# A change to a kernel

A Trainium2 kernel in Tile. Each change is traced through the code before it is run; then its result is given, and at the end why.

## The inputs

The reference program's inputs, by name, type and shape:

~~~text
L0_attn_x: float32 [16, 512, 128]
L0_attn_qkv_w: float32 [384, 128]
L0_attn_qkv_b: float32 [384]
L0_attn_proj_w: float32 [128, 128]
L0_attn_proj_b: float32 [128]
L0_ffn_router_w: float32 [160, 128]
L0_ffn_expert_bias: float32 [160]
L0_ffn_w_gate: float32 [160, 64, 128]
L0_ffn_w_down: float32 [160, 128, 64]
L0_ffn_w_gate_shared: float32 [64, 128]
L0_ffn_w_down_shared: float32 [128, 64]
L0_c: float32 [16, 128]
L0_wmod: float32 [128, 768]
~~~

## The kernel

This version passes the check below. Parts that the changes do not touch are left out, as marked.

~~~python
from contextlib import ExitStack
from itertools import chain
from types import SimpleNamespace
import concourse.bass as bass
import concourse.tile as tile
from concourse import mybir
from concourse._compat import with_exitstack
FP = mybir.dt.float32
BF = mybir.dt.bfloat16
I32 = mybir.dt.int32
AF = mybir.ActivationFunctionType
ALU = mybir.AluOpType
AX = mybir.AxisListType
PSUM = bass.MemoryType.PSUM
SA, CA, GA, SB, CB, GB = range(6)
NB = 16
S = 512
D = 128
P = 128
NBLK = S // P
H = 16
HD = 8
HP = 32
NG = H * HP // P
E = 160
I = 64
NC = E * I // P
NGR = 4
GB_ = NB // NGR
TB = GB_ * NBLK
TOPK = 8
NK = TOPK * TB + NC - 1
FAR = 1e30
TINY = 1e-30
EPS = 1e-5
TOPK_EPS = 1e-9
ROUTED = 2.5
SCALE = HD ** -0.5
OFF = [sum(S - P * a for a in range(i)) for i in range(NBLK + 1)]
@with_exitstack
def block_kernel(ctx: ExitStack, tc: tile.TileContext, t: dict, out: bass.AP):
    nc = tc.nc
    const = ctx.enter_context(tc.tile_pool(name="const", bufs=1))
    stats = ctx.enter_context(tc.tile_pool(name="stats", bufs=4))
    early = ExitStack()
    early_pool = early.enter_context(tc.tile_pool(name="early", bufs=1))
    def load(name, shape, dt=FP, rows=False, pool=const):
        dst = pool.tile(shape, dt, tag=name, name=name)
        nc.sync.dma_start(out=dst, in_=t[name].partition_broadcast(P) if rows else t[name])
        return dst
    x = const.tile([P, NB * NBLK, D], FP, tag="x", name="x")
    def load_x(eng, b):
        eng.dma_start(
            out=x[:, b * NBLK : (b + 1) * NBLK, :],
            in_=t["x"][b].rearrange("(n p) d -> p n d", p=P),
        )
    load_x(nc.gpsimd, 0)
    cT = load("cT", [D, NB])
    wmod = load("wmod", [D, 6 * D], pool=early_pool)
    c = SimpleNamespace(
        ident=load("ident", [P, P]),
        wqkv=load("wqkvT", [D, 3 * D], pool=early_pool),
        bqkv=load("bqkv", [P, 3 * D], rows=True, pool=early_pool),
        cos=load("cos", [P, NBLK, HD], pool=early_pool),
        sin=load("sin", [P, NBLK, HD], pool=early_pool),
        mask_q=load("mask_q", [P, P], pool=early_pool),
        mask_k=load("mask_k", [P, P], pool=early_pool),
    )
    for b in range(1, NB):
        load_x(nc.sync if b % 2 else nc.gpsimd, b)
    c.wproj = load("wprojT", [D, D], pool=early_pool)
    c.bproj = load("bproj", [D, 1])
    c.wrout = load("wroutT", [D, E])
    c.bias_e = load("bias_e", [P, E], rows=True)
    c.wgs = load("wgsT", [D, I])
    c.wds = load("wdsT", [I, D])
    c.bias_p = load("bias_p", [NC, 2])
    c.onesb = load("onesb", [P, P], BF)
    c.ones = load("ones", [P, 1])
    c.earlier = load("earlier", [P, P], BF)
    c.pairs = load("pairs", [NC, 2, NC])
    c.spread = load("spread", [NC, 2, E])
    c.blocks = load("blocks", [P, NK])
    c.slots = load("slots", [P, NK])
    c.wg = const.tile([D, NC, P + 2], FP, tag="wg", name="wg")
# ... lines 86 to 90 left out
    zeros = early_pool.tile([P, 1, D], FP, tag="zeros", name="zeros")
    nc.gpsimd.memset(zeros, 0.0)
    for rows in xg:
# ... lines 94 to 96 left out
    eps = const.tile([P, 1], FP, tag="eps", name="eps")
    nc.vector.memset(eps, EPS)
    mod = const.tile([D, 6, NB], FP, tag="mod", name="mod")
    with tc.tile_pool(name="pmod", bufs=1, space=PSUM) as pp, tc.tile_pool(
        name="smod", bufs=1
    ) as sp:
        sc = sp.tile([D, NB], FP)
        nc.scalar.activation(sc, cT, AF.Silu)
        pm = pp.tile([D, 6, NB], FP)
# ... lines 106 to 112 left out
        for k in (GA, GB):
            g = mod[:, k, :]
            sign = sp.tile([D, NB], FP)
            nc.vector.tensor_scalar(sign, g, 0.0, 2.0, ALU.is_ge, ALU.mult)
            nc.vector.tensor_scalar(sign, sign, 1.0, None, ALU.subtract)
            mag = sp.tile([D, NB], FP)
# ... lines 119 to 122 left out
    stat1 = const.tile([P, NB * NBLK, 2], FP, tag="stat1", name="stat1")
    stat2 = const.tile([P, NB * NBLK, 2], FP, tag="stat2", name="stat2")
    def moments(stat, n):
        six = stats.tile([P, 6], FP, tag="six", name="six")
        nc.vector.bn_stats(six, x[:, n, :])
        nc.vector.bn_aggr(stat[:, n, :], six)
    def invert(stat, sl):
        nc.scalar.activation(stat[:, sl, 1], stat[:, sl, 1], AF.Sqrt, bias=eps)
        nc.vector.reciprocal(stat[:, sl, 1], stat[:, sl, 1])
    def normalized(pool, stat, n):
        xn = pool.tile([P, D], FP, tag="xn", name="xn", bufs=4)
        nc.vector.tensor_scalar(
            xn, x[:, n, :], stat[:, n, 0:1], stat[:, n, 1:2], ALU.subtract, ALU.mult
        )
        return xn
    def first_statistics(blocks):
        for n in range(blocks.start, blocks.stop):
            moments(stat1, n)
        invert(stat1, blocks)
    first_statistics(slice(0, NBLK))
    attention(tc, c, x, mod, (stat1, stat2), (first_statistics, moments, normalized))
    early.close()
    invert(stat2, slice(0, NB * NBLK))
    experts(tc, c, t, x, mod, stat2, (xg, yg), out)
def drain(steps):
    for _ in steps:
        pass
def attention(tc, c, x, mod, statistics, normalization):
# ... lines 151 to 153 left out
    with ExitStack() as ctx:
        sb = ctx.enter_context(tc.tile_pool(name="attn", bufs=2))
        pads = ctx.enter_context(tc.tile_pool(name="pads", bufs=1))
        ps = ctx.enter_context(tc.tile_pool(name="attn_ps", bufs=1, space=PSUM))
        def bank2():
            return ps.tile([P, 2, S], FP, tag="s", name="s", bufs=3)
        kpad = pads.tile([P, NBLK, H, HP], FP, tag="kpad", name="kpad")
        qpads = [
            pads.tile([P, NBLK, H, HP], FP, tag=f"qpad{i}", name=f"qpad{i}") for i in range(2)
        ]
        vpads = [
            pads.tile([P, NBLK, H, HP], FP, tag=f"vpad{i}", name=f"vpad{i}") for i in range(2)
        ]
        for n, pad in enumerate((kpad, qpads[0], vpads[0], qpads[1], vpads[1])):
            (nc.gpsimd if n % 2 else nc.vector).memset(pad, 0.0)
        for pad in (kpad, *vpads):
            nc.gpsimd.memset(pad[:, :, :, HD : HD + 1], 1.0)
        def masked(sc, mask):
            nc.vector.tensor_tensor(sc, sc, mask.unsqueeze(1).broadcast_to([P, 2, P]), ALU.add)
        kTs, qTs = {}, {}
        def prepare(b):
            n0 = b * NBLK
            xns = [normalized(sb, stat1, n0 + j) for j in range(NBLK)]
            yield
            pt = bank2()
            for j in range(NBLK):
                nc.tensor.transpose(pt[:, 0, j * P : (j + 1) * P], xns[j], c.ident)
            hT = sb.tile([D, S], FP, tag="hT", name="hT")
            nc.vector.tensor_scalar(
                hT, pt[:, 0, :], mod[:, CA, b : b + 1], mod[:, SA, b : b + 1], ALU.mult, ALU.add
            )
            yield
            qpad, v = qpads[b % 2], vpads[b % 2]
            for half in range(2):
                js = slice(2 * half, 2 * half + 2)
                pq = bank2()
                for jj in range(2):
                    j = 2 * half + jj
                    nc.tensor.matmul(
                        pq[:, jj, 0 : 3 * D],
                        lhsT=hT[:, j * P : (j + 1) * P],
                        rhs=c.wqkv,
# ... lines 196 to 198 left out
                qk = sb.tile([P, 2, 2 * H, HD], FP, tag="qk", name="qk")
                nc.vector.tensor_tensor(
                    qk.rearrange("p j h d -> p j (h d)"),
                    pq[:, :, 0 : 2 * D],
                    c.bqkv[:, 0 : 2 * D].unsqueeze(1).broadcast_to([P, 2, 2 * D]),
                    ALU.add,
                )
                nc.vector.tensor_tensor(
                    v[:, js, :, 0:HD],
                    pq[:, :, 2 * D : 3 * D].rearrange("p j (h d) -> p j h d", d=HD),
                    c.bqkv[:, 2 * D : 3 * D]
                    .rearrange("p (h d) -> p h d", d=HD)
                    .unsqueeze(1)
                    .broadcast_to([P, 2, H, HD]),
                    ALU.add,
                )
                yield
                ra = sb.tile([P, 2, 2 * H, HD], FP, tag="ra", name="ra", bufs=1)
                rb = sb.tile([P, 2, 2 * H, HD], FP, tag="rb", name="rb", bufs=1)
                nc.gpsimd.tensor_tensor(
                    ra, qk, c.cos[:, js, :].unsqueeze(2).broadcast_to([P, 2, 2 * H, HD]), ALU.mult
                )
                lo, hi = slice(0, HD // 2), slice(HD // 2, HD)
                for to, of in ((lo, hi), (hi, lo)):
                    nc.vector.tensor_tensor(
                        rb[:, :, :, to],
                        qk[:, :, :, of],
                        c.sin[:, js, to].unsqueeze(2).broadcast_to([P, 2, 2 * H, HD // 2]),
                        ALU.mult,
                    )
                nc.vector.tensor_tensor(
                    qpad[:, js, :, 0:HD], ra[:, :, 0:H, :], rb[:, :, 0:H, :], ALU.add
                )
                nc.gpsimd.tensor_tensor(
                    kpad[:, js, :, 0:HD], ra[:, :, H:, :], rb[:, :, H:, :], ALU.add
                )
                yield
            for g in range(NG):
                kT = kTs[b, g] = sb.tile([P, S], FP, tag="kT", name="kT", bufs=6)
                qT = qTs[b, g] = sb.tile([P, S], FP, tag="qT", name="qT", bufs=5)
                pt = bank2()
                for side, pad in ((0, kpad), (1, qpad)):
                    for j in range(NBLK):
                        nc.tensor.transpose(
                            pt[:, side, j * P : (j + 1) * P],
                            pad[:, j, 4 * g : 4 * g + 4, :].rearrange("p h d -> p (h d)"),
                            c.ident,
                        )
                nc.scalar.copy(kT, pt[:, 0, :])
                nc.vector.tensor_copy(qT, pt[:, 1, :])
                yield
        def maxima(b, g):
            kT, qT, qpad = kTs[b, g], qTs[b, g], qpads[b % 2]
            for j in range(NBLK):
                n = P * (j + 1)
                for pr in range(2):
                    sc = bank2()
                    for a in range(2):
                        r = HP * (2 * pr + a)
                        nc.tensor.matmul(
                            sc[:, a, 0:n],
                            lhsT=qT[r : r + HD, j * P : (j + 1) * P],
                            rhs=kT[r : r + HD, 0:n],
                            start=True,
                            stop=True,
                        )
                    masked(sc[:, :, n - P : n], c.mask_q)
                    h = 4 * g + 2 * pr
                    nc.vector.tensor_reduce(
                        qpad[:, j, h : h + 2, HD], sc[:, :, 0:n], AX.X, ALU.max, negate=True
                    )
        def shifted(b, g):
            pt = bank2()
            for j in range(NBLK):
                nc.tensor.transpose(
                    pt[:, 0, j * P : (j + 1) * P],
                    qpads[b % 2][:, j, 4 * g : 4 * g + 4, :].rearrange("p h d -> p (h d)"),
                    c.ident,
                )
            qm = sb.tile([P, S], FP, tag="qm", name="qm")
            nc.scalar.copy(qm, pt[:, 0, :])
            return qm
        def exponentials(b, g, pr, qm):
            kT = kTs[b, g]
            pT = sb.tile([P, 2, OFF[NBLK]], FP, tag="pT", name="pT")
            for i in range(NBLK):
                n = S - P * i
                sc = bank2()
                for a in range(2):
                    r = HP * (2 * pr + a)
                    nc.tensor.matmul(
                        sc[:, a, 0:n],
                        lhsT=kT[r : r + HD + 1, i * P : (i + 1) * P],
                        rhs=qm[r : r + HD + 1, i * P : S],
                        start=True,
                        stop=True,
                    )
                masked(sc[:, :, 0:P], c.mask_k)
                nc.scalar.activation(
                    pT[:, :, OFF[i] : OFF[i] + n], sc[:, :, 0:n], AF.Exp, scale=SCALE
                )
            return pT
        def weighted(b, g, pr, pT, av):
            v = vpads[b % 2]
            for i in range(NBLK):
                for a in range(2):
                    r = 2 * pr + a
                    nc.tensor.matmul(
                        av[HP * r : HP * (r + 1), i * P : S],
                        lhsT=v[:, i, 4 * g + r, :],
                        rhs=pT[:, a, OFF[i] : OFF[i + 1]],
                        start=(i == 0),
                        stop=(i == NBLK - 1),
                    )
        def collect(g, av, att):
            avs = sb.tile([P, S], FP, tag="avs", name="avs")
            nc.scalar.copy(avs, av)
            yield
            pt = bank2()
            for j in range(NBLK):
                nc.tensor.transpose(
                    pt[:, 0, j * P : (j + 1) * P], avs[:, j * P : (j + 1) * P], c.ident
                )
            wide = pt[:, 0, :].rearrange("p (j h d) -> p j h d", j=NBLK, d=HP)
            rs = sb.tile([P, NBLK, P // HP], FP, tag="rs", name="rs")
            nc.vector.reciprocal(rs, wide[:, :, :, HD])
            n = HD * P // HP
            nc.vector.tensor_tensor(
                att[:, :, g * n : (g + 1) * n].rearrange("p j (h d) -> p j h d", d=HD),
                wide[:, :, :, 0:HD],
                rs.unsqueeze(3).broadcast_to([P, NBLK, P // HP, HD]),
                ALU.mult,
            )
            yield
        def project(b, att):
            n0 = b * NBLK
            pt = bank2()
            for j in range(NBLK):
                nc.tensor.transpose(pt[:, 0, j * P : (j + 1) * P], att[:, j, :], c.ident)
            aT = sb.tile([D, S], FP, tag="aT", name="aT")
            nc.scalar.copy(aT, pt[:, 0, :])
            yield
            py = bank2()
            nc.tensor.matmul(py[:, 0, :], lhsT=c.wproj, rhs=aT, start=True, stop=True)
            yT = sb.tile([D, S], FP, tag="yT", name="yT")
            nc.vector.tensor_scalar(
                yT, py[:, 0, :], c.bproj, mod[:, GA, b : b + 1], ALU.add, ALU.mult
            )
            yield
            pt = bank2()
            for j in range(NBLK):
                nc.tensor.transpose(
                    pt[:, 0, j * P : (j + 1) * P], yT[:, j * P : (j + 1) * P], c.ident
                )
            xb = x[:, n0 : n0 + NBLK, :]
            nc.vector.tensor_tensor(
                xb, xb, pt[:, 0, :].rearrange("p (j d) -> p j d", d=D), ALU.add
            )
            for j in range(NBLK):
                moments(stat2, n0 + j)
            yield
        drain(prepare(0))
        first_statistics(slice(NBLK, NB * NBLK))
        ending = iter(())
        for b in range(NB):
            coming = prepare(b + 1) if b + 1 < NB else iter(())
            att = sb.tile([P, NBLK, D], FP, tag="att", name="att")
            maxima(b, 0)
            for g in range(NG):
                qm = shifted(b, g)
                if g + 1 < NG:
                    maxima(b, g + 1)
                next(ending, None)
                av = ps.tile([P, S], FP, tag="av", name="av", bufs=2)
                last = None
                for pr in range(2):
                    pT = exponentials(b, g, pr, qm)
                    if last is not None:
                        weighted(b, g, *last, av)
                    last = (pr, pT)
                    next(ending, None)
                    next(coming, None)
                weighted(b, g, *last, av)
                next(coming, None)
                ended = collect(g, av, att)
                next(ended)
                ending = chain(ending, ended)
            drain(coming)
            ending = chain(ending, project(b, att))
        drain(ending)
def experts(tc, c, t, x, mod, stat2, slots, out):
    nc = tc.nc
    with ExitStack() as ctx:
        wp = ctx.enter_context(tc.tile_pool(name="moew", bufs=1))
        gp = ctx.enter_context(tc.tile_pool(name="group", bufs=2))
        sb = ctx.enter_context(tc.tile_pool(name="moe", bufs=2))
        ps = ctx.enter_context(tc.tile_pool(name="moe_ps", bufs=2, space=PSUM))
        def bank(shape=None, dt=FP):
            return ps.tile(shape or [P, S], dt, tag="m", name="m", bufs=4)
        wd = wp.tile([P, NC, D], FP, tag="wd", name="wd")
        for k in range(8):
            sl = slice(k * NC // 8, (k + 1) * NC // 8)
            nc.sync.dma_start(out=wd[:, sl, :], in_=t["wdT"][:, sl, :])
        class Group:
            def __init__(self, g):
                self.g = g
                self.h = gp.tile([P, TB, D], FP, tag="h", name="h")
                self.gate = gp.tile([P, GB_, D], FP, tag="gate", name="gate", bufs=3)
                self.scale = gp.tile([P, TB], FP, tag="scale", name="scale", bufs=3)
                self.idx = gp.tile([P, TB, 8], I32, tag="idx", name="idx", bufs=3)
                self.shift = gp.tile([P, NK, 2], FP, tag="shift", name="shift")
                self.pid = gp.tile([1, NK], I32, tag="pid", name="pid")
                self.m = gp.tile([P, TB, E], BF, tag="m", name="m", bufs=1)
                self.before = gp.tile([P, TB + 1, E], BF, tag="before", name="before", bufs=1)
                self.xg, self.yg = (pair[g % 2] for pair in slots)
        def route(gr, i):
# ... lines 415 to 427 left out
            row = sb.tile([P, 2, D], FP, tag="row", name="row")
# ... lines 429 to 446 left out
            hT = sb.tile([D, S], FP, tag="hT", name="hT", bufs=1)
            nc.scalar.copy(hT, pt)
            yield
            prob = sb.tile([P, NBLK, E], FP, tag="prob", name="prob", bufs=1)
# ... lines 451 to 469 left out
            top = sb.tile([P, NBLK, 8], FP, tag="top", name="top")
# ... lines 471 to 495 left out
            us = sb.tile([I, S], FP, tag="sh", name="us", bufs=1)
# ... lines 497 to 508 left out
            sh = sb.tile([P, NBLK, D], FP, tag="sh", name="sh", bufs=1)
# ... lines 510 to 518 left out
        def place(gr):
# ... lines 520 to 529 left out
            num = gp.tile([NC, 6], FP, tag="num", name="num", bufs=1)
            whole = gp.tile([NC, 1], I32, tag="whole", name="whole", bufs=1)
# ... lines 532 to 545 left out
            edge = gp.tile([NC, 2], FP, tag="edge", name="edge", bufs=1)
# ... lines 547 to 560 left out
            first = gp.tile([P, E], FP, tag="first", name="first", bufs=1)
            nc.vector.tensor_scalar(first, pb, 1.0, None, ALU.add)
            yield
            ended = gp.tile([NC, NK], FP, tag="ended", name="ended", bufs=1)
            nc.vector.tensor_scalar(ended, c.blocks[:NC, :], edge[:, 1:2], None, ALU.is_ge)
            of = gp.tile([NC, NK], FP, tag="of", name="of", bufs=1)
# ... lines 567 to 572 left out
            lim = gp.tile([P, 2, NK], FP, tag="lim", name="lim", bufs=1)
# ... lines 574 to 596 left out
            for u in range(TB // 2):
# ... lines 598 to 608 left out
                key = sb.tile([P, 2, E], FP, tag="key", name="key", bufs=1)
# ... lines 610 to 613 left out
                eight = sb.tile([P, 2, 8], FP, tag="eight", name="eight")
# ... lines 615 to 635 left out
        NQ = (NK + 3) // 4
        class Quad:
            def __init__(self, gr, q):
                self.gr, self.q = gr, q
                self.n = min(4, NK - 4 * q)
                self.w = self.n * P
                self.rows = slice(4 * q * P, (4 * q + self.n) * P)
            def load(self):
                self.xs = sb.tile([P, 4, D], FP, tag="xs", name="xs", bufs=3)
                nc.sync.dma_start(
                    out=self.xs[:, : self.n, :],
                    in_=self.gr.xg[self.rows, :].rearrange("(n p) d -> p n d", p=P),
                )
            def turn(self):
# ... lines 650 to 659 left out
                self.xT = sb.tile([P, S], FP, tag="xT", name="xT")
                nc.vector.tensor_copy(self.xT[:, : self.w], pt[:, : self.w])
            def up(self):
                n = self.n
                pu = ps.tile([P, 4, 256], FP, tag="u", name="u", bufs=2)
# ... lines 665 to 672 left out
                z = sb.tile([P, 4, 2], FP, tag="z", name="z", bufs=3)
                zi = sb.tile([P, 4, 2], FP, tag="zi", name="zi", bufs=3)
# ... lines 675 to 681 left out
                self.u = sb.tile([P, 4, P + 2], FP, tag="su", name="su")
# ... lines 683 to 689 left out
            def back(self):
                pt = bank()
                for j in range(self.n):
                    nc.tensor.transpose(pt[:, j * P : (j + 1) * P], self.u[:, j, 0:P], c.ident)
                self.hT = sb.tile([P, S], FP, tag="hwT", name="hwT")
                nc.scalar.copy(self.hT[:, : self.w], pt[:, : self.w])
            def down(self):
# ... lines 697 to 705 left out
                y = sb.tile([P, 4, D], FP, tag="y", name="y")
# ... lines 707 to 711 left out
        def combine(gr, i):
            b = gr.g * GB_ + i
            n0, t0 = b * NBLK, i * NBLK
            o = sb.tile([P, NBLK, D], FP, tag="o", name="o", bufs=1)
            for j in range(NBLK):
                got = sb.tile([P, 8, D], FP, tag="got", name="got")
# ... lines 718 to 727 left out
                s = sb.tile([P, D], FP, tag="s", name="s")
# ... lines 729 to 740 left out
        def compute(gr, beside):
            quads = [Quad(gr, q) for q in range(NQ)]
            for i in range(-2, NQ + 3):
                for stage, q in (("load", i + 2), ("turn", i), ("up", i - 1), ("back", i - 2), ("down", i - 3)):
                    if 0 <= q < NQ:
                        getattr(quads[q], stage)()
                next(beside, None)
            drain(beside)
        def arrive(gr):
            for i in range(GB_):
                yield from route(gr, i)
# ... lines 752 to 754 left out
        groups.append(Group(1))
        drain(arrive(groups[1]))
        beside = [place(groups[1])]
        for g in range(NGR):
            if g + 2 < NGR:
                groups.append(Group(g + 2))
                beside.append(arrive(groups[g + 2]))
            compute(groups[g], chain(*beside))
            beside = [chain(*(combine(groups[g], i) for i in range(GB_)))]
            if g + 2 < NGR:
                beside.append(place(groups[g + 2]))
        drain(chain(*beside))
_OUT = (NB, S, D)
def _constants():
    import ml_dtypes
    import numpy as np
    bf = ml_dtypes.bfloat16
    half = HD // 2
    freqs = np.float32(1.0) / np.float32(10000.0) ** (
        np.arange(half, dtype=np.float32) / np.float32(half)
    )
    angles = np.arange(S, dtype=np.float32)[:, None] * freqs[None, :].astype(np.float32)
    cos, sin = np.cos(angles), np.sin(angles)
    by_block = lambda a: np.ascontiguousarray(
        a.reshape(NBLK, P, HD).transpose(1, 0, 2).astype(np.float32)
    )
    above = np.triu(np.ones((P, P), np.float32), k=1) * np.float32(-1e30)
    pair, expert = np.arange(NC), np.arange(E)
    slot, block = np.arange(P), np.arange(NK)
    return {
        "cos": by_block(np.concatenate([cos, cos], -1)),
        "sin": by_block(np.concatenate([-sin, sin], -1)),
        "ident": np.eye(P, dtype=np.float32),
        "onesb": np.ones((P, P), bf),
        "ones": np.ones((P, 1), np.float32),
        "earlier": np.triu(np.ones((P, P)), k=1).astype(bf),
        "pairs": np.stack(
            [pair[:, None] < pair[None, :], pair[:, None] <= pair[None, :]], 1
        ).astype(np.float32),
        "spread": np.stack(
            [pair[:, None] == expert // 2, (pair[:, None] == expert // 2) & (expert % 2 == 1)], 1
        ).astype(np.float32),
        "blocks": np.tile(block.astype(np.float32), (P, 1)),
        "slots": (slot[:, None] + P * block[None, :]).astype(np.float32),
        "mask_q": above,
        "mask_k": above.T,
    }
def kernel(**inputs):
    import numpy as np
    import concourse.bacc as bacc
    from concourse.bass_utils import run_bass_kernel_spmd
    a = {k.removeprefix("L0_"): np.asarray(v) for k, v in inputs.items()}
    arrays = {
        "x": a["attn_x"],
        "cT": a["c"].T,
        "wmod": a["wmod"],
        "wqkvT": a["attn_qkv_w"].T,
        "bqkv": a["attn_qkv_b"],
        "wprojT": a["attn_proj_w"].T,
        "bproj": a["attn_proj_b"].reshape(D, 1),
        "wroutT": a["ffn_router_w"].T,
        "bias_e": a["ffn_expert_bias"],
        "wgsT": a["ffn_w_gate_shared"].T,
        "wdsT": a["ffn_w_down_shared"].T,
        "bias_p": a["ffn_expert_bias"].reshape(NC, 2),
        "wgT": np.concatenate(
            [
                a["ffn_w_gate"].transpose(2, 0, 1).reshape(D, NC, P),
                a["ffn_router_w"].T.reshape(D, NC, 2),
            ],
            -1,
        ),
        "wdT": a["ffn_w_down"].transpose(0, 2, 1).reshape(NC, P, D).transpose(1, 0, 2),
    }
    arrays |= _constants()
    nc = bacc.Bacc("TRN2", target_bir_lowering=False, num_devices=1)
    given, aps = {}, {}
    for name, v in arrays.items():
        v = np.ascontiguousarray(v)
        given[f"in_{name}"] = v
        aps[name] = nc.dram_tensor(
            f"in_{name}", v.shape, mybir.dt.from_np(v.dtype), kind="ExternalInput"
        ).ap()
    out = nc.dram_tensor("out", _OUT, FP, kind="ExternalOutput").ap()
    with tile.TileContext(nc) as tc:
        block_kernel(tc, aps, out)
    r = run_bass_kernel_spmd(nc, [given], core_ids=[0])
    return r.results[0]["out"]
~~~

## The check

Each version is built for the chip and then run in the instruction-level simulator with its race detector on. The run must end, and the outputs must be finite and agree with the reference within bounds. A version can fail by a data race, a semaphore race, a deadlock, NaN or inf, wrong values, a read of memory that it has not written, or a refusal by the build. The simulator fills memory that was never written with NaN and refuses most reads of bytes that still belong to an earlier tile. Tile gives a tile its slot at its first write; tiles of one tag take their slots in the order in which the code first writes them, while other ready work may be reordered; a deadlock over slots is found when the kernel is built.

## Change 1, to the kernel above

~~~diff
--- before.py
+++ after.py
@@ -21,7 +21,11 @@
 H = 16
 HD = 8
 HP = 32
-NG = H * HP // P
+GH = P // HP
+NG = H // GH
+NREP = 4
+MROW = 96
+VW = 168
 E = 160
 I = 64
 NC = E * I // P
@@ -59,12 +63,14 @@
     wmod = load("wmod", [D, 6 * D], pool=early_pool)
     c = SimpleNamespace(
         ident=load("ident", [P, P]),
-        wqkv=load("wqkvT", [D, 3 * D], pool=early_pool),
-        bqkv=load("bqkv", [P, 3 * D], rows=True, pool=early_pool),
-        cos=load("cos", [P, NBLK, HD], pool=early_pool),
-        sin=load("sin", [P, NBLK, HD], pool=early_pool),
-        mask_q=load("mask_q", [P, P], pool=early_pool),
-        mask_k=load("mask_k", [P, P], pool=early_pool),
+        wqk=load("wqk", [D, 2, 2, D], pool=early_pool),
+        bqk=load("bqk", [D, 2, 2], pool=early_pool),
+        wv=load("wvT", [D, D], pool=early_pool),
+        bv=load("bv", [P, D], rows=True, pool=early_pool),
+        turn=load("turn", [D, 2, S], pool=early_pool),
+        identb=load("identb", [P, P], BF, pool=early_pool),
+        mask_q=load("mask_q", [P, P], BF, pool=early_pool),
+        mask_k=load("mask_k", [P, P], BF, pool=early_pool),
     )
     for b in range(1, NB):
         load_x(nc.sync if b % 2 else nc.gpsimd, b)
@@ -147,6 +153,8 @@
 def drain(steps):
     for _ in steps:
         pass
+def heads_of(v):
+    return v[:, :, 0 : H * (HD + 1)].rearrange("p n (h e) -> p n h e", e=HD + 1)
 def attention(tc, c, x, mod, statistics, normalization):
     nc = tc.nc
     stat1, stat2 = statistics
@@ -157,169 +165,179 @@
         ps = ctx.enter_context(tc.tile_pool(name="attn_ps", bufs=1, space=PSUM))
         def bank2():
             return ps.tile([P, 2, S], FP, tag="s", name="s", bufs=3)
-        kpad = pads.tile([P, NBLK, H, HP], FP, tag="kpad", name="kpad")
-        qpads = [
-            pads.tile([P, NBLK, H, HP], FP, tag=f"qpad{i}", name=f"qpad{i}") for i in range(2)
-        ]
-        vpads = [
-            pads.tile([P, NBLK, H, HP], FP, tag=f"vpad{i}", name=f"vpad{i}") for i in range(2)
-        ]
-        for n, pad in enumerate((kpad, qpads[0], vpads[0], qpads[1], vpads[1])):
-            (nc.gpsimd if n % 2 else nc.vector).memset(pad, 0.0)
-        for pad in (kpad, *vpads):
-            nc.gpsimd.memset(pad[:, :, :, HD : HD + 1], 1.0)
-        def masked(sc, mask):
-            nc.vector.tensor_tensor(sc, sc, mask.unsqueeze(1).broadcast_to([P, 2, P]), ALU.add)
-        kTs, qTs = {}, {}
+        def bank(shape=None, dt=FP):
+            return ps.tile(shape or [P, S], dt, tag="o", name="o", bufs=1)
+        reps = []
+        for i in range(NREP):
+            pair = [
+                pads.tile([P, GH, S], BF, tag=f"{side}rep{i}", name=f"{side}rep{i}")
+                for side in "qk"
+            ]
+            for n, rep in enumerate(pair):
+                (nc.vector if (i + n) % 2 else nc.gpsimd).memset(rep, 0.0)
+            nc.gpsimd.memset(pair[1][MROW : MROW + 3], 1.0)
+            reps.append(pair)
+        vs = [pads.tile([P, NBLK, VW], FP, tag=f"v{i}", name=f"v{i}") for i in range(3)]
+        for v in vs:
+            nc.gpsimd.memset(v, 0.0)
+            nc.gpsimd.memset(heads_of(v)[:, :, :, HD : HD + 1], 1.0)
+        parts = [tc.dram_tile([2, 3, D, S], BF, name=f"parts{i}") for i in range(3)]
         def prepare(b):
             n0 = b * NBLK
             xns = [normalized(sb, stat1, n0 + j) for j in range(NBLK)]
             yield
-            pt = bank2()
-            for j in range(NBLK):
-                nc.tensor.transpose(pt[:, 0, j * P : (j + 1) * P], xns[j], c.ident)
+            pt = bank()
+            for j in range(NBLK):
+                nc.tensor.transpose(pt[:, j * P : (j + 1) * P], xns[j], c.ident)
             hT = sb.tile([D, S], FP, tag="hT", name="hT")
-            nc.vector.tensor_scalar(
-                hT, pt[:, 0, :], mod[:, CA, b : b + 1], mod[:, SA, b : b + 1], ALU.mult, ALU.add
+            nc.scalar.activation(
+                hT, pt, AF.Identity, bias=mod[:, SA, b : b + 1], scale=mod[:, CA, b : b + 1]
             )
             yield
-            qpad, v = qpads[b % 2], vpads[b % 2]
-            for half in range(2):
-                js = slice(2 * half, 2 * half + 2)
+            rot = []
+            for n in range(2):
                 pq = bank2()
-                for jj in range(2):
-                    j = 2 * half + jj
+                for side in range(2):
                     nc.tensor.matmul(
-                        pq[:, jj, 0 : 3 * D],
-                        lhsT=hT[:, j * P : (j + 1) * P],
-                        rhs=c.wqkv,
+                        pq[:, side, :],
+                        lhsT=c.wqk[:, n, side, :],
+                        rhs=hT,
                         start=True,
                         stop=True,
                     )
-                qk = sb.tile([P, 2, 2 * H, HD], FP, tag="qk", name="qk")
-                nc.vector.tensor_tensor(
-                    qk.rearrange("p j h d -> p j (h d)"),
-                    pq[:, :, 0 : 2 * D],
-                    c.bqkv[:, 0 : 2 * D].unsqueeze(1).broadcast_to([P, 2, 2 * D]),
-                    ALU.add,
-                )
-                nc.vector.tensor_tensor(
-                    v[:, js, :, 0:HD],
-                    pq[:, :, 2 * D : 3 * D].rearrange("p j (h d) -> p j h d", d=HD),
-                    c.bqkv[:, 2 * D : 3 * D]
-                    .rearrange("p (h d) -> p h d", d=HD)
-                    .unsqueeze(1)
-                    .broadcast_to([P, 2, H, HD]),
-                    ALU.add,
-                )
-                yield
-                ra = sb.tile([P, 2, 2 * H, HD], FP, tag="ra", name="ra", bufs=1)
-                rb = sb.tile([P, 2, 2 * H, HD], FP, tag="rb", name="rb", bufs=1)
-                nc.gpsimd.tensor_tensor(
-                    ra, qk, c.cos[:, js, :].unsqueeze(2).broadcast_to([P, 2, 2 * H, HD]), ALU.mult
-                )
-                lo, hi = slice(0, HD // 2), slice(HD // 2, HD)
-                for to, of in ((lo, hi), (hi, lo)):
-                    nc.vector.tensor_tensor(
-                        rb[:, :, :, to],
-                        qk[:, :, :, of],
-                        c.sin[:, js, to].unsqueeze(2).broadcast_to([P, 2, 2 * H, HD // 2]),
+                r = sb.tile([P, 2, S], FP, tag="rot", name="rot")
+                for side in range(2):
+                    nc.vector.scalar_tensor_tensor(
+                        r[:, side, :],
+                        pq[:, side, :],
+                        c.bqk[:, n, side : side + 1],
+                        c.turn[:, n, :],
+                        ALU.add,
                         ALU.mult,
                     )
-                nc.vector.tensor_tensor(
-                    qpad[:, js, :, 0:HD], ra[:, :, 0:H, :], rb[:, :, 0:H, :], ALU.add
-                )
-                nc.gpsimd.tensor_tensor(
-                    kpad[:, js, :, 0:HD], ra[:, :, H:, :], rb[:, :, H:, :], ALU.add
-                )
+                rot.append(r)
                 yield
-            for g in range(NG):
-                kT = kTs[b, g] = sb.tile([P, S], FP, tag="kT", name="kT", bufs=6)
-                qT = qTs[b, g] = sb.tile([P, S], FP, tag="qT", name="qT", bufs=5)
-                pt = bank2()
-                for side, pad in ((0, kpad), (1, qpad)):
-                    for j in range(NBLK):
-                        nc.tensor.transpose(
-                            pt[:, side, j * P : (j + 1) * P],
-                            pad[:, j, 4 * g : 4 * g + 4, :].rearrange("p h d -> p (h d)"),
-                            c.ident,
-                        )
-                nc.scalar.copy(kT, pt[:, 0, :])
-                nc.vector.tensor_copy(qT, pt[:, 1, :])
-                yield
-        def maxima(b, g):
-            kT, qT, qpad = kTs[b, g], qTs[b, g], qpads[b % 2]
-            for j in range(NBLK):
-                n = P * (j + 1)
-                for pr in range(2):
-                    sc = bank2()
-                    for a in range(2):
-                        r = HP * (2 * pr + a)
-                        nc.tensor.matmul(
-                            sc[:, a, 0:n],
-                            lhsT=qT[r : r + HD, j * P : (j + 1) * P],
-                            rhs=kT[r : r + HD, 0:n],
-                            start=True,
-                            stop=True,
-                        )
-                    masked(sc[:, :, n - P : n], c.mask_q)
-                    h = 4 * g + 2 * pr
-                    nc.vector.tensor_reduce(
-                        qpad[:, j, h : h + 2, HD], sc[:, :, 0:n], AX.X, ALU.max, negate=True
-                    )
-        def shifted(b, g):
-            pt = bank2()
+            pv = bank([P, NBLK, D])
+            for j in range(NBLK):
+                nc.tensor.matmul(
+                    pv[:, j, :], lhsT=hT[:, j * P : (j + 1) * P], rhs=c.wv, start=True, stop=True
+                )
+            nc.vector.tensor_tensor(
+                heads_of(vs[b % 3])[:, :, :, 0:HD],
+                pv.rearrange("p j (h d) -> p j h d", d=HD),
+                c.bv.rearrange("p (h d) -> p h d", d=HD)
+                .unsqueeze(1)
+                .broadcast_to([P, NBLK, H, HD]),
+                ALU.add,
+            )
+            yield
+            r, t = rot
+            nc.gpsimd.tensor_tensor(r, r, t, ALU.add)
+            yield
+            three = sb.tile([P, 2, 3, S], BF, tag="three", name="three")
+            nc.scalar.copy(three[:, :, 0, :], r)
+            nc.vector.tensor_tensor(r, r, three[:, :, 0, :], ALU.subtract)
+            yield
+            nc.scalar.copy(three[:, :, 1, :], r)
+            nc.vector.tensor_tensor(three[:, :, 2, :], r, three[:, :, 1, :], ALU.subtract)
+            nc.sync.dma_start(
+                out=parts[b % 3].rearrange("s i p t -> p s i t"), in_=three
+            )
+            yield
+        def fetch(gg):
+            b, g = divmod(gg, NG)
+            gs = slice(GH * HD * g, GH * HD * (g + 1))
+            of = parts[b % 3][:, :, gs, :].rearrange("s i (d h) t -> s i d (h t)", h=GH)
+            q, k = (rep.rearrange("r h t -> r (h t)") for rep in reps[gg % NREP])
+            for i in range(3):
+                r = slice(3 * HD * i, 3 * HD * (i + 1))
+                nc.sync.dma_start(
+                    out=q[r], in_=of[0, i].unsqueeze(0).broadcast_to([3, HD, GH * S])
+                )
+                nc.sync.dma_start(out=k[r], in_=of[1])
+        mins = {}
+        def maxima(gg, j, pr):
+            q, k = reps[gg % NREP]
+            n = P * (j + 1)
+            sc = bank2()
+            for a in range(2):
+                h = 2 * pr + a
+                nc.tensor.matmul(
+                    sc[:, a, 0:n],
+                    lhsT=q[0:MROW, h, j * P : (j + 1) * P],
+                    rhs=k[0:MROW, h, 0:n],
+                    start=True,
+                    stop=False,
+                )
+                nc.tensor.matmul(
+                    sc[:, a, n - P : n], lhsT=c.identb, rhs=c.mask_q, start=False, stop=True
+                )
+            if gg not in mins:
+                mins[gg] = sb.tile([P, NBLK, GH], FP, tag="mins", name="mins", bufs=3)
+            nc.vector.tensor_reduce(
+                mins[gg][:, j, 2 * pr : 2 * pr + 2], sc[:, :, 0:n], AX.X, ALU.max, negate=True
+            )
+        def shift(gg):
+            m = mins.pop(gg)
+            ms = sb.tile([P, NBLK, 3, GH], BF, tag="ms", name="ms")
+            nc.vector.tensor_copy(ms[:, :, 0, :], m)
+            nc.vector.tensor_tensor(m, m, ms[:, :, 0, :], ALU.subtract)
+            nc.vector.tensor_copy(ms[:, :, 1, :], m)
+            nc.vector.tensor_tensor(ms[:, :, 2, :], m, ms[:, :, 1, :], ALU.subtract)
+            yield
+            pm = bank([3 * GH, S], BF)
             for j in range(NBLK):
                 nc.tensor.transpose(
-                    pt[:, 0, j * P : (j + 1) * P],
-                    qpads[b % 2][:, j, 4 * g : 4 * g + 4, :].rearrange("p h d -> p (h d)"),
-                    c.ident,
-                )
-            qm = sb.tile([P, S], FP, tag="qm", name="qm")
-            nc.scalar.copy(qm, pt[:, 0, :])
-            return qm
-        def exponentials(b, g, pr, qm):
-            kT = kTs[b, g]
-            pT = sb.tile([P, 2, OFF[NBLK]], FP, tag="pT", name="pT")
-            for i in range(NBLK):
-                n = S - P * i
-                sc = bank2()
-                for a in range(2):
-                    r = HP * (2 * pr + a)
-                    nc.tensor.matmul(
-                        sc[:, a, 0:n],
-                        lhsT=kT[r : r + HD + 1, i * P : (i + 1) * P],
-                        rhs=qm[r : r + HD + 1, i * P : S],
-                        start=True,
-                        stop=True,
-                    )
-                masked(sc[:, :, 0:P], c.mask_k)
-                nc.scalar.activation(
-                    pT[:, :, OFF[i] : OFF[i] + n], sc[:, :, 0:n], AF.Exp, scale=SCALE
-                )
-            return pT
-        def weighted(b, g, pr, pT, av):
-            v = vpads[b % 2]
-            for i in range(NBLK):
-                for a in range(2):
-                    r = 2 * pr + a
-                    nc.tensor.matmul(
-                        av[HP * r : HP * (r + 1), i * P : S],
-                        lhsT=v[:, i, 4 * g + r, :],
-                        rhs=pT[:, a, OFF[i] : OFF[i + 1]],
-                        start=(i == 0),
-                        stop=(i == NBLK - 1),
-                    )
+                    pm[:, j * P : (j + 1) * P], ms[:, j].rearrange("p i h -> p (i h)"), c.identb
+                )
+            mT = sb.tile([3 * GH, S], BF, tag="mT", name="mT")
+            nc.scalar.copy(mT, pm)
+            q = reps[gg % NREP][0]
+            for i in range(3):
+                nc.sync.dma_start(
+                    out=q[MROW + i : MROW + i + 1], in_=mT[GH * i : GH * (i + 1), :]
+                )
+            yield
+        def exponentials(gg, i, pr, pT):
+            q, k = reps[gg % NREP]
+            n = S - P * i
+            sc = bank2()
+            for a in range(2):
+                h = 2 * pr + a
+                nc.tensor.matmul(
+                    sc[:, a, 0:n],
+                    lhsT=k[:, h, i * P : (i + 1) * P],
+                    rhs=q[:, h, i * P : S],
+                    start=True,
+                    stop=False,
+                )
+                nc.tensor.matmul(
+                    sc[:, a, 0:P], lhsT=c.identb, rhs=c.mask_k, start=False, stop=True
+                )
+            nc.scalar.activation(
+                pT[:, 2 * pr : 2 * pr + 2, 0:n], sc[:, :, 0:n], AF.Exp, scale=SCALE
+            )
+        def weighted(gg, i, pT, av):
+            b, g = divmod(gg, NG)
+            for r in range(GH):
+                at = (GH * g + r) * (HD + 1)
+                nc.tensor.matmul(
+                    av[HP * r : HP * (r + 1), i * P : S],
+                    lhsT=vs[b % 3][:, i, at : at + HP],
+                    rhs=pT[:, r, 0 : S - P * i],
+                    start=(i == 0),
+                    stop=(i == NBLK - 1),
+                )
         def collect(g, av, att):
             avs = sb.tile([P, S], FP, tag="avs", name="avs")
             nc.scalar.copy(avs, av)
             yield
-            pt = bank2()
+            pt = bank()
             for j in range(NBLK):
                 nc.tensor.transpose(
-                    pt[:, 0, j * P : (j + 1) * P], avs[:, j * P : (j + 1) * P], c.ident
-                )
-            wide = pt[:, 0, :].rearrange("p (j h d) -> p j h d", j=NBLK, d=HP)
+                    pt[:, j * P : (j + 1) * P], avs[:, j * P : (j + 1) * P], c.ident
+                )
+            wide = pt.rearrange("p (j h d) -> p j h d", j=NBLK, d=HP)
             rs = sb.tile([P, NBLK, P // HP], FP, tag="rs", name="rs")
             nc.vector.reciprocal(rs, wide[:, :, :, HD])
             n = HD * P // HP
@@ -332,59 +350,72 @@
             yield
         def project(b, att):
             n0 = b * NBLK
-            pt = bank2()
-            for j in range(NBLK):
-                nc.tensor.transpose(pt[:, 0, j * P : (j + 1) * P], att[:, j, :], c.ident)
-            aT = sb.tile([D, S], FP, tag="aT", name="aT")
-            nc.scalar.copy(aT, pt[:, 0, :])
-            yield
-            py = bank2()
-            nc.tensor.matmul(py[:, 0, :], lhsT=c.wproj, rhs=aT, start=True, stop=True)
-            yT = sb.tile([D, S], FP, tag="yT", name="yT")
+            pt = bank()
+            for j in range(NBLK):
+                nc.tensor.transpose(pt[:, j * P : (j + 1) * P], att[:, j, :], c.ident)
+            aT = sb.tile([D, S], FP, tag="aT", name="aT", bufs=1)
+            nc.scalar.copy(aT, pt)
+            yield
+            py = bank()
+            nc.tensor.matmul(py, lhsT=c.wproj, rhs=aT, start=True, stop=True)
+            yT = sb.tile([D, S], FP, tag="yT", name="yT", bufs=1)
             nc.vector.tensor_scalar(
-                yT, py[:, 0, :], c.bproj, mod[:, GA, b : b + 1], ALU.add, ALU.mult
+                yT, py, c.bproj, mod[:, GA, b : b + 1], ALU.add, ALU.mult
             )
             yield
-            pt = bank2()
+            pt = bank()
             for j in range(NBLK):
                 nc.tensor.transpose(
-                    pt[:, 0, j * P : (j + 1) * P], yT[:, j * P : (j + 1) * P], c.ident
+                    pt[:, j * P : (j + 1) * P], yT[:, j * P : (j + 1) * P], c.ident
                 )
             xb = x[:, n0 : n0 + NBLK, :]
-            nc.vector.tensor_tensor(
-                xb, xb, pt[:, 0, :].rearrange("p (j d) -> p j d", d=D), ALU.add
-            )
+            nc.vector.tensor_tensor(xb, xb, pt.rearrange("p (j d) -> p j d", d=D), ALU.add)
+            yield
             for j in range(NBLK):
                 moments(stat2, n0 + j)
             yield
+        NGG = NB * NG
         drain(prepare(0))
+        fetch(0)
+        fetch(1)
         first_statistics(slice(NBLK, NB * NBLK))
-        ending = iter(())
-        for b in range(NB):
-            coming = prepare(b + 1) if b + 1 < NB else iter(())
-            att = sb.tile([P, NBLK, D], FP, tag="att", name="att")
-            maxima(b, 0)
-            for g in range(NG):
-                qm = shifted(b, g)
-                if g + 1 < NG:
-                    maxima(b, g + 1)
+        drain(prepare(1))
+        for gg in range(2):
+            for j in reversed(range(NBLK)):
+                for pr in range(2):
+                    maxima(gg, j, pr)
+            drain(shift(gg))
+        fetch(2)
+        shifting, ending, coming = iter(()), iter(()), iter(())
+        for gg in range(NGG):
+            b, g = divmod(gg, NG)
+            if g == 0:
+                drain(coming)
+                coming = prepare(b + 2) if b + 2 < NB else iter(())
+                att = sb.tile([P, NBLK, D], FP, tag="att", name="att")
+            if gg + 3 < NGG:
+                fetch(gg + 3)
+            av = ps.tile([P, S], FP, tag="av", name="av", bufs=1)
+            last = None
+            for i in range(NBLK):
+                pT = sb.tile([P, GH, S], FP, tag="pT", name="pT", bufs=3)
+                for pr in range(2):
+                    exponentials(gg, i, pr, pT)
+                    if gg + 2 < NGG:
+                        maxima(gg + 2, NBLK - 1 - i, pr)
+                if last is not None:
+                    weighted(gg, *last, av)
+                last = (i, pT)
+                next(shifting, None)
                 next(ending, None)
-                av = ps.tile([P, S], FP, tag="av", name="av", bufs=2)
-                last = None
-                for pr in range(2):
-                    pT = exponentials(b, g, pr, qm)
-                    if last is not None:
-                        weighted(b, g, *last, av)
-                    last = (pr, pT)
-                    next(ending, None)
-                    next(coming, None)
-                weighted(b, g, *last, av)
                 next(coming, None)
-                ended = collect(g, av, att)
-                next(ended)
-                ending = chain(ending, ended)
-            drain(coming)
-            ending = chain(ending, project(b, att))
+            weighted(gg, *last, av)
+            ended = collect(g, av, att)
+            next(ended)
+            ending = chain(ending, ended)
+            shifting = shift(gg + 2) if gg + 2 < NGG else iter(())
+            if g == NG - 1:
+                ending = chain(ending, project(b, att))
         drain(ending)
 def experts(tc, c, t, x, mod, stat2, slots, out):
     nc = tc.nc
@@ -765,6 +796,9 @@
                 beside.append(place(groups[g + 2]))
         drain(chain(*beside))
 _OUT = (NB, S, D)
+def _dims():
+    import numpy as np
+    return np.tile(np.repeat(np.arange(HD), GH), NG)
 def _constants():
     import ml_dtypes
     import numpy as np
@@ -774,16 +808,19 @@
         np.arange(half, dtype=np.float32) / np.float32(half)
     )
     angles = np.arange(S, dtype=np.float32)[:, None] * freqs[None, :].astype(np.float32)
-    cos, sin = np.cos(angles), np.sin(angles)
-    by_block = lambda a: np.ascontiguousarray(
-        a.reshape(NBLK, P, HD).transpose(1, 0, 2).astype(np.float32)
+    cos, sin = np.cos(angles).T, np.sin(angles).T
+    turn = np.stack(
+        [
+            np.concatenate([cos, cos])[_dims()],
+            np.concatenate([-sin, sin])[_dims()],
+        ],
+        1,
     )
     above = np.triu(np.ones((P, P), np.float32), k=1) * np.float32(-1e30)
     pair, expert = np.arange(NC), np.arange(E)
     slot, block = np.arange(P), np.arange(NK)
     return {
-        "cos": by_block(np.concatenate([cos, cos], -1)),
-        "sin": by_block(np.concatenate([-sin, sin], -1)),
+        "turn": turn.astype(np.float32),
         "ident": np.eye(P, dtype=np.float32),
         "onesb": np.ones((P, P), bf),
         "ones": np.ones((P, 1), np.float32),
@@ -796,20 +833,27 @@
         ).astype(np.float32),
         "blocks": np.tile(block.astype(np.float32), (P, 1)),
         "slots": (slot[:, None] + P * block[None, :]).astype(np.float32),
-        "mask_q": above,
-        "mask_k": above.T,
+        "identb": np.eye(P, dtype=np.float32).astype(bf),
+        "mask_q": above.astype(bf),
+        "mask_k": above.T.astype(bf),
     }
 def kernel(**inputs):
     import numpy as np
     import concourse.bacc as bacc
     from concourse.bass_utils import run_bass_kernel_spmd
     a = {k.removeprefix("L0_"): np.asarray(v) for k, v in inputs.items()}
+    order = np.arange(D).reshape(NG, GH, HD).transpose(0, 2, 1).reshape(D)
+    both = np.stack([order, order ^ (HD // 2)])
+    wqk = a["attn_qkv_w"][: 2 * D].reshape(2, D, D)[:, both]
+    bqk = a["attn_qkv_b"][: 2 * D].reshape(2, D)[:, both]
     arrays = {
         "x": a["attn_x"],
         "cT": a["c"].T,
         "wmod": a["wmod"],
-        "wqkvT": a["attn_qkv_w"].T,
-        "bqkv": a["attn_qkv_b"],
+        "wqk": wqk.transpose(3, 1, 0, 2),
+        "bqk": bqk.transpose(2, 1, 0),
+        "wvT": a["attn_qkv_w"][2 * D :].T,
+        "bv": a["attn_qkv_b"][2 * D :],
         "wprojT": a["attn_proj_w"].T,
         "bproj": a["attn_proj_b"].reshape(D, 1),
         "wroutT": a["ffn_router_w"].T,
~~~

### Trace

1. The diff in order.
- Constants: GH=4, NG=4, NREP=4, MROW=96, VW=168.
- Loads: wqk, bqk, wv, bv, turn, identb and BF masks replace wqkv, bqkv, cos, sin and FP masks.
- PSUM: tag "s" (3 × 2 banks), new "o" (1), "av" cut to 1.
- SBUF: four q/k `reps`, three `vs`, DRAM `parts` × 3; the pads, kT, qT and qm go.
- `prepare` makes rotated q/k, splits them into three BF parts and stores them; `fetch` replicates them.
- `maxima`, `shift`, `exponentials` and `weighted` are rewritten; `collect` and `project` move to `bank()`.
- The main loop runs two groups ahead. The host arrays are permuted.
- Left-out lines: those of block_kernel (among them where xg and yg are made) and of place, route, turn, down and combine are not guessed at.

2. PSUM space. "s" is [P,2,512] FP, 4 KiB, so 2 banks × 3 = 6; "av" takes 1; "o" takes 1, also for `bank([3 * GH, S], BF)`, padded to a bank. The total is 8 of 8, and the pmod pool is closed by its `with`. It fits exactly.

3. SBUF. The old pads were 5 × 8192 = 40960; the new are 8 × 4096 + 3 × 2688 = 40832. In the attn pool kT/qT/qm (13 × 2048) go; rot (8192), three (12288) and a larger pT (24576 against 20480) arrive, and aT/yT halve. The early pool gains about 3.6 KiB. The net falls, so space is no concern.

4. Host permutation. `order` at row (g,d,h) is channel 32g+8h+d, and `order ^ 4` flips d's half. wqk after indexing is [side,n,out,in]; `transpose(3, 1, 0, 2)` gives [in,n,side,out], matching `c.wqk[:, n, side, :]`. bqk becomes [D,n,side], matching `c.bqk[:, n, side : side + 1]`. `_dims()` yields d for each row; turn n=0 is cos, n=1 is -sin for d<4 and +sin otherwise. The old code had rb[lo] = qk[hi] × (-sin), the same product. The bias is added before the rotation in both versions. The names wqk, bqk, wvT, bv, turn and identb all exist in `arrays` or `_constants`.

5. Operand legality in `prepare`. scalar_tensor_tensor has one PSUM tensor, one SBUF tensor and an SBUF pointer scalar; the Trainium skill's PSUM page allows at most one PSUM tensor input on VectorE. The GpSimd add `nc.gpsimd.tensor_tensor(r, r, t, ALU.add)` touches SBUF only. `r, t = rot` shadows nothing, since attention has no t.

6. Three-way split. `three` slot 0 = bf(r), r -= slot 0, slot 1 = bf(r), slot 2 = the rest. The store views parts as "p s i t" against three [P,2,3,512]; the shapes agree.

7. `fetch`. gs is 32 rows, `(d h) t -> d (h t)` gives [2,3,8,2048], strides merging because h steps S. For i=0,1,2, q[24i:24i+24] receives part i three times; k's 24 rows receive parts 0,1,2. Rows 0..71 therefore hold all nine part pairs × 8 dims. Is [24,2048] against [3,8,2048] a mismatch? The counts are both 49152 elements and flatten in the same order; whether the builder wants equal rank the Trainium skill does not say. The same question stands for `q[MROW + i : MROW + i + 1]` [1,4,512] against mT[4i:4i+4] [4,512]: 2048 each, order (h t). The data mapping is right in each case.

8. Unwritten rows? `memset(rep, 0.0)` fills all 128 rows of every q and k; rows 72..95 and 99..127 stay zero; k rows 96..98 become 1.0. maxima reads 0:96, exponentials all 128. q rows 96..98 hold -max in three parts from `shift`. mT rows are (i h), so 4i..4i+3 is part i for four heads. This closes.

9. Order for fetch against prepare. prepare(0) is drained, then fetch(0), fetch(1); prepare(1) is drained before the loop. Trip gg=0: fetch(3), b=0. gg=1: fetch(4), b=1, stored. gg=4: `drain(coming)` finds prepare(2) already finished; gg=5: fetch(8), b=2. gg=60: fetch(63); gg=61 has none. Each reader follows its writer in code, and Tile derives the semaphores for tiles, `parts` being allocated with `tc.dram_tile`.

10. Reuse. fetch(gg+3) overwrites slot (gg-1)%4, whose last reader, exponentials(gg-1), was traced one trip earlier. It leaves rows 96..98; shift(gg+2) rewrites them during trip gg+1, before exponentials(gg+2). prepare(b+2) writes vs and parts slot (b-1)%3; batch b-1's last weighted and fetch both precede it.

11. Accumulation. First matmul `sc[:, a, 0:n]` start=True, then the mask on `n - P : n`, start=False. On the PSUM page a matmul without first_mm adds where the bit is set; the first one set bits 0:n, so the mask adds. Each `a` is its own 2 KiB bank, so one start does not clear the other's. identb × mask_q gives mask[query,key], above the diagonal; mask_k is its transpose for [key,query]. Both agree with the old broadcast additions.

12. `weighted`. at = 9(4g+r), at most 135, +32 = 167 ≤ 168. Columns 0..7 are v, 8 is ones, the rest are neighbouring heads or zeros, finite and ignored: collect reads 0:HD and HD. Output quadrants 32r are separate; the i=0 start covers 0:512, so avs reads nothing unwritten. pT[:, r, 0 : S - P*i] is exactly what both pr calls wrote.

13. Slot deadlock with "o" and "av" at one buffer? Each `bank()` tile in prepare, shift, collect and project is written and fully read before the next yield: pt to hT, pv to v, pm to mT, pt to att, py to yT. No step opens a second "o" with the first unread. av is copied by `next(ended)` at the end of its trip; the next av is first written at i=1 of the next trip. mins has 3 buffers with two live: maxima(gg+3) opens one, then shift pops gg+2. pT has 3 with two live. No cycle arises.

14. Generators. shift needs 2 steps and gets 4 per trip; `ending` gets 4 per trip for one collect step plus project's 4, and collect always precedes project in the chain. att has 2 buffers and project(b) falls in batch b+1, before batch b+2's first write. prepare(1) follows first_statistics(4..63).

15. `shift` types. ms is BF, identb BF and pm BF; the PSUM page says transposes write the input dtype. Each transpose has 128 unit-step columns at a 256-byte offset, so pairs are aligned words. mT is read from PSUM by ScalarE, legal for 2-byte data. The three-part max loses only about fp32 rounding.

16. Weighing. No fault was found on the printed lines. The riskiest new access is the DRAM round trip through `parts` into `q[r]` and `k[r]`: the steps of `coming` and the three-deep `parts` rotation place every store before its fetch. The remaining doubt is the unequal DMA ranks and tracking of the DRAM tile. The forecast is a pass.

Verdict before the run: it passes the check (chance of passing: 77 in 100).

### Result

The version passed the check. It also gave the right result on a Trainium2 chip.

## Why change 1 passed

A near version produced NaN or inf:

~~~text
NonfiniteError: rs_1941 has 56 nonfinite elements, 0.341796875%
~~~

From that version to this one:

~~~diff
--- before.py
+++ after.py
@@ -387,6 +387,5 @@
             drain(shift(gg))
         fetch(2)
-        ending = iter(())
-        coming = iter(())
+        shifting, ending, coming = iter(()), iter(()), iter(())
         for gg in range(NGG):
             b, g = divmod(gg, NG)
@@ -408,4 +407,5 @@
                     weighted(gg, *last, av)
                 last = (i, pT)
+                next(shifting, None)
                 next(ending, None)
                 next(coming, None)
@@ -413,5 +413,6 @@
             ended = collect(g, av, att)
             next(ended)
-            ending = chain(ending, shift(gg + 2) if gg + 2 < NGG else iter(()), ended)
+            ending = chain(ending, ended)
+            shifting = shift(gg + 2) if gg + 2 < NGG else iter(())
             if g == NG - 1:
                 ending = chain(ending, project(b, att))
~~~

It could most easily break in the schedule of `shift`, whose second step writes q rows 96..98 that `exponentials` reads at the top of its trip. Python order fixes this: `shifting = shift(gg + 2)` is set after trip gg. `next(shifting, None)` runs four times in trip gg+1, while `shift` has two yields. Both steps are therefore written before trip gg+2, and Tile orders those accesses.

The near version put `shift` into `ending`, four steps per trip. After trip 3 the queue is shift(5), one collect step, project(0). Trip 4 takes 2+1+1. Trip 5 takes project's other three steps and only the first of shift(6), the split. In trip 6 `exponentials` for i=0 is written before the next step, so it uses group 2's maxima, left in slot 2 since `fetch` spares those rows. With a foreign shift, exp can overflow, or all terms of a row can vanish. A row sum of zero or NaN has a nonfinite reciprocal, while an infinite sum has a reciprocal of zero.

The message names `rs`, printed as the reciprocal of that sum in `collect`; that it is this tile is likely. Its ratio implies 16384 elements, and the printed `rs` has 2048, which `collect` reads broadcast over `HD` = 8. The rule is Tile's: dependencies follow the order written, so a late write to a tile that was already written leaves stale but initialised data.

The trace in hindsight. Two steps are loosely worded. In step 10, the slot that `fetch(gg + 3)` fills gets its rows 96..98 from shift(gg+3) in trip gg+2, while shift(gg+2) writes the slot before it. In step 15 the tile read from PSUM is `pm`, and `mT` is its copy in SBUF. Steps 10 and 14 decided it: "rewrites them during trip gg+1, before exponentials(gg+2)" and "needs 2 steps and gets 4 per trip", which the near version breaks at trip 6. Step 16 ranked the `parts` round trip as riskiest instead; steps 9 and 10 close that too. The pass settles the doubts left open in steps 7 and 16: the DMAs with unequal shapes were accepted, the data through the DRAM tile came out right, and the chip run agrees. Step 3's conclusion that space is no concern and step 13's absence of a slot cycle are borne out by the build.

To carry over. When generators spread a producer over a software pipeline, count the yields queued ahead of it, including the occasional long one, and check that its last step is written before the consumer's first read.
